# Attention-value matmul grouping on the tensor engine, and a share of the first batch's operand split moved from GpSimd to ScalarE

A Trainium2 kernel in raw Bass, reviewed for correctness before it was run.

## The reference

~~~python
import numpy as np
import jax
import jax.numpy as jnp
def _softmax(x, axis=-1):
    return jax.nn.softmax(x, axis=axis)
def _gelu(x):
    return jax.nn.gelu(x, approximate=True)
def _silu(x):
    return jax.nn.silu(x)
def _sigmoid(x):
    return jax.nn.sigmoid(x)
def _layernorm(x, axis=-1, eps=1e-05):
    m = jnp.mean(x, axis=axis, keepdims=True)
    v = jnp.var(x, axis=axis, keepdims=True)
    return (x - m) / jnp.sqrt(v + eps)
def _scatter_add(tgt, idx, src, axis=0):
    return tgt.at[idx].add(src)
def _segment_sum(src, seg, n):
    return jax.ops.segment_sum(src, seg, n)
kernel_name = 'mk_sandwich_d1_jaxref_r4_3bc11c'
def setup_inputs(seed: int=0):
    np.random.seed(seed)
    _w = jnp.asarray
    def _L0_attn_setup():
        import jax, jax.numpy as jnp
        import numpy as np
        D_MODEL = 256
        N_HEADS = 16
        HEAD_DIM = D_MODEL // N_HEADS
        def _rope(x):
            B = x.shape[0]
            half = HEAD_DIM // 2
            theta = 1.0 / 10000.0 ** (jnp.arange(0, HEAD_DIM, 2, dtype=jnp.float32) / HEAD_DIM)
            pos = jnp.arange(B, dtype=jnp.float32)
            ang = pos[:, None] * theta[None, :]
            ang2 = jnp.concatenate([ang, ang], axis=-1)
            cos = jnp.cos(ang2)[:, None, None, :]
            sin = jnp.sin(ang2)[:, None, None, :]
            neg_half = jnp.concatenate([x[..., :half], -x[..., half:]], axis=-1)
            return x * cos + neg_half * sin
        key = jax.random.key(seed)
        k_x, k_q, k_k, k_v = jax.random.split(key, 4)
        B, S = (4, 512)
        scale = 1.0 / np.sqrt(D_MODEL)
        x = jax.random.normal(k_x, (B, S, D_MODEL), dtype=jnp.float32)
        Wq = jax.random.normal(k_q, (D_MODEL, D_MODEL), dtype=jnp.float32) * scale
        Wk = jax.random.normal(k_k, (D_MODEL, D_MODEL), dtype=jnp.float32) * scale
        Wv = jax.random.normal(k_v, (D_MODEL, D_MODEL), dtype=jnp.float32) * scale
        return {'x': x, 'Wq': Wq, 'Wk': Wk, 'Wv': Wv}
    _L0_attn_in = _L0_attn_setup()
    def _L0_ffn_setup():
        import jax, jax.numpy as jnp
        import numpy as np
        B, S, D, F, E = (1, 256, 256, 1024, 8)
        EPS = 1e-05
        def _sublayer(xs, g, b, W1e, b1e, W2e, b2e):
            mu = jnp.mean(xs, axis=-1, keepdims=True)
            var = jnp.mean(jnp.square(xs - mu), axis=-1, keepdims=True)
            h = (xs - mu) * jax.lax.rsqrt(var + EPS) * g + b
            return xs + jax.nn.relu(h @ W1e.T + b1e) @ W2e.T + b2e
        key = jax.random.key(seed)
        ks = jax.random.split(key, 4)
        x = jax.random.normal(ks[0], (B, S, D), jnp.float32)
        centroids = jax.random.normal(ks[1], (E, D), jnp.float32) * 0.1
        gamma = jnp.ones((E, D), jnp.float32)
        beta = jnp.zeros((E, D), jnp.float32)
        W1 = jax.random.normal(ks[2], (E, F, D), jnp.float32) * 0.02
        b1 = jnp.zeros((E, F), jnp.float32)
        W2 = jax.random.normal(ks[3], (E, D, F), jnp.float32) * 0.02
        b2 = jnp.zeros((E, D), jnp.float32)
        return {'x': x, 'centroids': centroids, 'gamma': gamma, 'beta': beta, 'W1': W1, 'b1': b1, 'W2': W2, 'b2': b2}
    _L0_ffn_in = _L0_ffn_setup()
    _d = {'L0_attn_x': _L0_attn_in['x'], 'L0_attn_Wq': _L0_attn_in['Wq'], 'L0_attn_Wk': _L0_attn_in['Wk'], 'L0_attn_Wv': _L0_attn_in['Wv'], 'L0_ffn_centroids': _L0_ffn_in['centroids'], 'L0_ffn_gamma': _L0_ffn_in['gamma'], 'L0_ffn_beta': _L0_ffn_in['beta'], 'L0_ffn_W1': _L0_ffn_in['W1'], 'L0_ffn_b1': _L0_ffn_in['b1'], 'L0_ffn_W2': _L0_ffn_in['W2'], 'L0_ffn_b2': _L0_ffn_in['b2']}
    _x0 = _d['L0_attn_x']
    _d['L0_attn_x'] = jax.random.normal(jax.random.fold_in(jax.random.key(seed), 1), (8, 512, 256), dtype=_x0.dtype)
    del _x0
    return _d
def reference(L0_attn_x, L0_attn_Wq, L0_attn_Wk, L0_attn_Wv, L0_ffn_centroids, L0_ffn_gamma, L0_ffn_beta, L0_ffn_W1, L0_ffn_b1, L0_ffn_W2, L0_ffn_b2):
    def _L0_attn_ref(x, Wq, Wk, Wv):
        import jax, jax.numpy as jnp
        import numpy as np
        D_MODEL = 256
        N_HEADS = 16
        HEAD_DIM = D_MODEL // N_HEADS
        def _rope(x):
            B = x.shape[0]
            half = HEAD_DIM // 2
            theta = 1.0 / 10000.0 ** (jnp.arange(0, HEAD_DIM, 2, dtype=jnp.float32) / HEAD_DIM)
            pos = jnp.arange(B, dtype=jnp.float32)
            ang = pos[:, None] * theta[None, :]
            ang2 = jnp.concatenate([ang, ang], axis=-1)
            cos = jnp.cos(ang2)[:, None, None, :]
            sin = jnp.sin(ang2)[:, None, None, :]
            neg_half = jnp.concatenate([x[..., :half], -x[..., half:]], axis=-1)
            return x * cos + neg_half * sin
        B, S, D = x.shape
        q = (x @ Wq.T).reshape(B, S, N_HEADS, HEAD_DIM)
        k = (x @ Wk.T).reshape(B, S, N_HEADS, HEAD_DIM)
        v = (x @ Wv.T).reshape(B, S, N_HEADS, HEAD_DIM)
        q = _rope(q)
        k = _rope(k)
        q = q.transpose(0, 2, 1, 3)
        k = k.transpose(0, 2, 1, 3)
        v = v.transpose(0, 2, 1, 3)
        scores = jnp.einsum('bhqd,bhkd->bhqk', q, k) / np.sqrt(HEAD_DIM)
        weights = jax.nn.softmax(scores, axis=-1)
        out = jnp.einsum('bhqk,bhkd->bhqd', weights, v)
        return out.transpose(0, 2, 1, 3).reshape(B, S, D)
    def _L0_ffn_ref(x, centroids, gamma, beta, W1, b1, W2, b2):
        import jax, jax.numpy as jnp
        import numpy as np
        B, S, D, F, E = (1, 256, 256, 1024, 8)
        EPS = 1e-05
        def _sublayer(xs, g, b, W1e, b1e, W2e, b2e):
            mu = jnp.mean(xs, axis=-1, keepdims=True)
            var = jnp.mean(jnp.square(xs - mu), axis=-1, keepdims=True)
            h = (xs - mu) * jax.lax.rsqrt(var + EPS) * g + b
            return xs + jax.nn.relu(h @ W1e.T + b1e) @ W2e.T + b2e
        feats = x.reshape(-1, x.shape[-1])
        scores = jax.lax.stop_gradient(feats @ centroids.T)
        expert = jnp.argmax(scores, axis=1)
        onehot = jax.nn.one_hot(expert, E, dtype=feats.dtype)
        alpha = jax.nn.sigmoid(jnp.sum(feats * centroids[expert], axis=-1, keepdims=True))
        ys = jax.vmap(_sublayer, in_axes=(None, 0, 0, 0, 0, 0, 0))(feats, gamma, beta, W1, b1, W2, b2)
        y = jnp.einsum('te,etd->td', onehot, ys)
        out = alpha * y + (1.0 - alpha) * feats
        return out.reshape(x.shape)
    x = L0_attn_x
    x = x + _layernorm(_L0_attn_ref(_layernorm(x, axis=-1), L0_attn_Wq, L0_attn_Wk, L0_attn_Wv), axis=-1)
    x = x + _layernorm(_L0_ffn_ref(_layernorm(x, axis=-1), L0_ffn_centroids, L0_ffn_gamma, L0_ffn_beta, L0_ffn_W1, L0_ffn_b1, L0_ffn_W2, L0_ffn_b2), axis=-1)
    return x
_drawn_inputs = setup_inputs
def setup_inputs(seed=0):
    import zlib
    import numpy as np
    out = dict(_drawn_inputs(seed))
    spreads = {'L0_ffn_gamma': (1.0, 0.6),
     'L0_ffn_beta': (0.0, 0.8),
     'L0_ffn_b1': (0.0, 0.49),
     'L0_ffn_b2': (0.0, 0.1)}
    factors = {}
    for name, (base, spread) in spreads.items():
        noise = np.random.default_rng([zlib.crc32(name.encode()), seed]).standard_normal(out[name].shape)
        drawn = base * np.exp(spread * noise) if base else spread * noise
        out[name] = jnp.asarray(drawn.astype(out[name].dtype))
    for name, factor in factors.items():
        out[name] = (out[name] * factor).astype(out[name].dtype)
    return out
~~~

## The kernel before

This version passed the check below.

Parts that the change does not touch are left out, as marked.

~~~python
from contextlib import ExitStack
import numpy as np
import concourse.bass as bass
from concourse import mybir
from concourse.alu_op_type import AluOpType as ALU
ACT = mybir.ActivationFunctionType
F32 = mybir.dt.float32
BF16 = mybir.dt.bfloat16
I32 = mybir.dt.int32
U32 = mybir.dt.uint32
AX = mybir.AxisListType.X
P = 128
EPS = 1e-5
BATCHES, SEQ, DIM = 8, 512, 256
HEADS, HEAD = 16, 16
CHUNKS = DIM // P
TILES = SEQ // P
GROUPS = 4
UNIT_HEADS = HEADS // GROUPS
UNITS = BATCHES * GROUPS
TOKENS = BATCHES * SEQ
TOKEN_TILES = TOKENS // P
EXPERTS, HIDDEN = 8, 1024
BLOCKS = HIDDEN // P
SLOTS = (TOKENS - EXPERTS) // P + EXPERTS
ROW = 2 * DIM
SKIP = 2 * TOKENS
Q_PARTS = (0, 0, 1, 1, 0, 2)
K_PARTS = (0, 1, 0, 1, 2, 0)
STACK = len(Q_PARTS) * HEAD
MAX_PARTS = 3
FULL = STACK + MAX_PARTS
C_IDENT, C_BELOW, C_ROPE, C_COUNT, C_PART, C_END = 0, P, 2 * P, 2 * P + BATCHES, 3 * P + BATCHES, 3 * P + BATCHES + 1
RING = 6
AHEAD = 4
LOOPED = (SLOTS - AHEAD) // RING * RING
PEELED = SLOTS - LOOPED
FILLS = 4
LOADS = 6
def wait(eng, sem, value):
    if not isinstance(value, int) or value > 0:
        eng.wait_ge(sem, value)
def wait_alone(eng, sem, value, passed):
    eng.wait_ge(sem, value).then_inc(passed, 1)
def build(nc, x, wqt, wkt, wvt, cent, cent_t, gamma_t, beta_t, w1t, b1_t, w2t, b2, consts, minus_ones, out):
    ctx = ExitStack()
    with ctx:
        def sb(name, shape, dt=F32):
            return ctx.enter_context(nc.sbuf_tensor(name, shape, dt))
        def sem(name):
            return ctx.enter_context(nc.semaphore(name))
        def dram(name, shape, dt=F32):
            return nc.dram_tensor(name, shape, dt, kind="Internal").ap()
# ... lines 54 to 64 left out
        normedT = sb("normedT", [P, CHUNKS, SEQ])
        parts = sb("parts", [P, 4, MAX_PARTS, SEQ], BF16)
        rest = sb("rest", [P, 2, SEQ])
        QUARTER = HEADS * SEQ
        store = sb("store", [P, 4, QUARTER])
        stacks = store[:, 0:2, :].bitcast(BF16).rearrange("p a (k h n) -> p a k h n", k=2, h=HEADS)
        QS, KS = stacks[:, :, 0], stacks[:, :, 1]
        probs = store[:, 2:4, :].rearrange("p u (h t q) -> p u h t q", h=UNIT_HEADS, t=TILES)
        values = sb("values", [P, 2, TILES, HEADS, 32])
        row_max = sb("row_max", [P, 2, UNIT_HEADS * TILES])
        max_parts = sb("max_parts", [UNIT_HEADS * TILES, 2, MAX_PARTS, P], BF16)
        max_rest = sb("max_rest", [UNIT_HEADS * TILES, 2, P])
        outT = sb("outT", [P, SEQ])
        attn = sb("attn", [P, 2, TILES, DIM])
        inv_sum = sb("inv_sum", [P, TILES, UNIT_HEADS])
        rows = sb("rows", [P, TILES, ROW])
        featsT = normedT
# ... lines 82 to 87 left out
        score_bank = [ctx.enter_context(nc.psum_tensor(f"score_bank{i}", [P, SEQ], F32)) for i in range(3)]
        keyed_bank = [ctx.enter_context(nc.psum_tensor(f"keyed_bank{i}", [P, SEQ], F32)) for i in range(2)]
        value_bank = ctx.enter_context(nc.psum_tensor("value_bank", [P, SEQ], F32))
        misc = [ctx.enter_context(nc.psum_tensor(f"misc{i}", [P, SEQ], F32)) for i in range(2)]
# ... lines 92 to 187 left out
        NPAR = 2 * CHUNKS + BLOCKS
# ... lines 189 to 247 left out
        def sp_parts_out(sp, b, par, half):
            for kind in (0, 1):
                job = 2 * half + kind
                sp.wait_ge(s_part3, 4 * b + job + 1)
                sp.dma_start(parts_dram[par, job].rearrange("k p n -> p k n"),
                             parts[:, job]).then_inc(s_parts_out[half], 16)
        def sp_stack(sp, b, par, half, kinds=(0, 1)):
            wait(sp, s_keyed, 64 * (b - 1) if not isinstance(b, int) else max(0, 64 * (b - 1)))
            sp.wait_ge(s_parts_out[half], 32 * (b + 1))
            for kind in kinds:
                stack, order = ((QS, Q_PARTS), (KS, K_PARTS))[kind]
                for blk, part in enumerate(order):
                    src = parts_dram[par, 2 * half + kind, part].rearrange("(h d) n -> d h n", d=HEAD)
                    sp.dma_start(stack[blk * HEAD:(blk + 1) * HEAD, par, half * 8:half * 8 + 8, :],
                                 src).then_inc(s_stack[half], 16)
        def sp_max_out(sp, b, group):
            k = group % 2
            sp.wait_ge(s_m3, 4 * b + group + 1)
            sp.dma_start(max_dram[k].rearrange("m r n -> r m n"), max_parts[:, k]).then_inc(s_m_out[k], 16)
        def sp_max_rows(sp, b, group, par):
            k = group % 2
            sp.wait_ge(s_m_out[k], (2 * b + group // 2 + 1) * 16)
            rows_of = QS[STACK:FULL, par, 4 * group:4 * group + 4, :].rearrange("m h (t q) -> m (h t) q", t=TILES)
            sp.dma_start(rows_of, max_dram[k]).then_inc(s_m_row[k], 16)
# ... lines 272 to 274 left out
        def sp_weights(sp, tile, src, e):
            sp.dma_start(tile[:, e], src[e]).then_inc(s_weights, 16)
        def sp_batch(sp, b, par, first=False, last=False):
            if not last:
                sp_load_x(sp, b + 1)
# ... lines 280 to 301 left out
            if last:
                sp.wait_ge(s_pv, 4 * b)
                sp.dma_start(cent_all, cent.partition_broadcast(P)).then_inc(s_par, 16)
                sp.wait_ge(s_keyed, 64 * b + 32)
# ... lines 306 to 314 left out
        def _(sp):
# ... lines 316 to 336 left out
            for e in (5, 7):
                sp_weights(sp, w2, w2t, e)
            sp.wait_ge(s_pv, UNITS - 1)
            for e in range(4):
                sp_weights(sp, w1, w1t, e)
            sp.wait_ge(s_pv, UNITS)
            for e in range(4, 8):
                sp_weights(sp, w1, w1t, e)
# ... lines 345 to 348 left out
        def score_place(i):
            if i == 4 * UNIT_HEADS - 1:
                return 1, 2
            return i % 3, (4, 2, 4)[i] if i < 3 else 3
        def pe_normed_t(c):
            for t in range(TILES):
                last = nc.tensor.transpose(misc[c][:, t * P:(t + 1) * P], x_in[:, t, c * P:(c + 1) * P], ident)
            last.then_inc(s_nT_ps, 1)
        def pe_project(bank, weight, half, chunks=range(CHUNKS)):
            for c in chunks:
                last = nc.tensor.matmul(misc[bank][:], weight[:, c, half * P:(half + 1) * P], normedT[:, c, :],
                                        start=(c == 0), stop=(c == CHUNKS - 1))
            if c == CHUNKS - 1:
                last.then_inc(s_qk_ps, 1)
        def pe_values(bank, pair, which=range(2)):
            for i in which:
                t = 2 * pair + i
                for c in range(CHUNKS):
                    last = nc.tensor.matmul(misc[bank][:, i * DIM:(i + 1) * DIM], normedT[:, c, t * P:(t + 1) * P],
                                            wv[:, c, :], start=(c == 0), stop=(c == CHUNKS - 1))
            if i == 1:
                last.then_inc(s_v_ps, 1)
        def pe_max_t(bank, k):
            nc.tensor.transpose(misc[bank][0:UNIT_HEADS * TILES, 0:P], row_max[:, k, :], ident).then_inc(s_mT_ps, 1)
        def pe_out_t(bank):
            for t in range(TILES):
                last = nc.tensor.transpose(misc[bank][:, t * P:(t + 1) * P], outT[:, t * P:(t + 1) * P], ident)
            last.then_inc(s_out_ps, 1)
        def pe_feats_t(c):
            for t in range(TILES):
                last = nc.tensor.transpose(misc[c][:, t * P:(t + 1) * P], rows[:, t, c * P:(c + 1) * P], ident)
            last.then_inc(s_fT_ps, 1)
        def pe_expert_scores():
            for c in range(CHUNKS):
                last = nc.tensor.matmul(misc[0][0:EXPERTS, :], centT[:, c, :], featsT[:, c, :],
                                        start=(c == 0), stop=(c == CHUNKS - 1))
            last.then_inc(s_sc_ps, 1)
        def pe_expert_scores_t():
            for t in range(TILES):
                last = nc.tensor.transpose(misc[0][:, t * P:(t + 1) * P], scoreT[:, t * P:(t + 1) * P], ident)
            last.then_inc(s_scT_ps, 1)
        def pe_score(pe, tile_no, i, par, group):
            head, t = 4 * group + i // TILES, i % TILES
            bank, back = score_place(i)
            wait(pe, s_rowmax, tile_no - back + 1)
            nc.tensor.matmul(score_bank[bank][:], QS[0:STACK, par, head, t * P:(t + 1) * P],
                             KS[0:STACK, par, head, :], start=True, stop=True).then_inc(s_score, 1)
        def pe_keyed(pe, tile_no, i, par, group):
            head, t = 4 * group + i // TILES, i % TILES
            wait(pe, s_exp, tile_no - 1)
            nc.tensor.matmul(keyed_bank[i % 2][:], KS[0:FULL, par, head, t * P:(t + 1) * P],
                             QS[0:FULL, par, head, :], start=True, stop=True).then_inc(s_keyed, 1)
        def pe_values_sum(t, j, k, par, group):
            return nc.tensor.matmul(value_bank[32 * j:32 * j + 32, :], values[:, par, t, 4 * group + j, :],
                                    probs[:, k, j, t, :], start=(t == 0), stop=(t == TILES - 1),
                                    tile_position=(0, 32 * j))
        def pe_unit_start(pe, b, group, par, scoring):
            v = 4 * b + group
            pe.wait_ge(s_m_row[group % 2], (2 * b + group // 2 + 1) * 16)
            if scoring:
                half_b = b if group < 2 else b + 1
                pe.wait_ge(s_stack[1 if group < 2 else 0], 192 * (half_b + 1))
        def pe_slot(pe, b, par, s, first=False, last=False):
            g, j = s // 4, s % 4
            u = 4 * b + g
            scoring = not (last and g >= 2)
            v_par, v_group = (par, g + 2) if g < 2 else (1 - par, g - 2)
            if j == 0:
                pe_unit_start(pe, b, g, par, scoring)
            w_par, w_group = (par, g - 1) if g else (1 - par, 3)
            for c in range(TILES):
                i = TILES * j + c
                if scoring:
                    pe_score(pe, 16 * (u + 2) + i, i, v_par, v_group)
                pe_keyed(pe, 16 * u + i, i, par, g)
                pe_jobs(pe, b, par, s, c, first, last)
                if first and g == 0:
                    continue
                for head in ((), (), (0, 1), (2, 3))[c] if j == 0 else (c,):
                    if j == 0 and head == 0:
                        wait(pe, s_outT, u - 1)
                    done = pe_values_sum(j, head, (g + 1) % 2, w_par, w_group)
            if j == 3 and not (first and g == 0):
                done.then_inc(s_pv, 1)
        def pe_max_job(pe, b, group, bank):
            pe.wait_ge(s_rowmax, 16 * (4 * b + group + 1))
            pe_max_t(bank, group % 2)
        def pe_out_job(pe, w, bank):
            pe.wait_ge(s_outT, w + 1)
            pe_out_t(bank)
        def pe_jobs(pe, b, par, s, c, first, last):
            at = (s, c)
            if at == (0, 2):
                pe_max_job(pe, b, 1, 0)
            if at == (1, 0) and not first:
                wait(pe, s_attn, 4 * b - 2)
                pe_out_job(pe, 4 * b - 2, 1)
            if at == (2, 2) and not last:
                pe.wait_ge(s_normed, TILES * (b + 2))
                pe.wait_ge(s_mrest, 4 * b + 2)
                pe_normed_t(0)
            if at == (2, 3) and not last:
                if first:
                    pe.wait_ge(s_v, 2)
                else:
                    pe.wait_ge(s_attn, 4 * b - 1)
                pe_normed_t(1)
# ... lines 456 to 465 left out
            if at == (4, 2):
                if last:
                    pe.wait_ge(s_mrest, 4 * b + 2)
                else:
                    pe.wait_ge(s_rest, 4 * (b + 1) + 1)
                pe_max_job(pe, b, 2, 0)
            if at == (5, 0) and not first:
                if last:
                    pe.wait_ge(s_attn, 4 * b - 1)
                else:
                    pe.wait_ge(s_rest, 4 * (b + 1) + 2)
                pe_out_job(pe, 4 * b - 1, 1)
            if at == (6, 0) and not last:
# ... lines 479 to 482 left out
            if at == (6, 2) and not last:
                if first:
                    pe.wait_ge(s_rest, 6)
                else:
                    pe.wait_ge(s_attn, 4 * b)
# ... lines 488 to 490 left out
            if at == (7, 2) and not last:
                pe.wait_ge(s_rest, 4 * (b + 1) + 3)
                pe_values(0, 0, (0,))
            if at == (7, 3) and not last:
                pe_values(0, 0, (1,))
            if at == (8, 2):
                if last:
                    pe.wait_ge(s_attn, 4 * b)
                else:
                    pe.wait_ge(s_rest, 4 * (b + 1) + 4)
                pe_max_job(pe, b, 3, 1)
            if at == (9, 0):
# ... lines 503 to 559 left out
        def pe_slot_step(pe, r, k):
# ... lines 561 to 565 left out
            if not known or n + 2 < SLOTS:
                pe_tok_t(pe, n + 2, k % 2)
            else:
                pe.wait_ge(s_y, n - 1)
            pe_second(pe, n, k % 2, expert)
        @block.tensor
        def _(pe):
            pe.wait_ge(s_const, 16 * LOADS)
# ... lines 574 to 579 left out
            pe_project(1, wk, 0)
            pe.wait_ge(s_rest, 1)
            pe_project(0, wq, 1)
            pe.wait_ge(s_rest, 2)
            pe_project(1, wk, 1)
            pe.wait_ge(s_rest, 3)
            pe_values(0, 0)
            pe.wait_ge(s_rest, 4)
            pe_values(1, 1)
            for v in range(2):
                pe.wait_ge(s_stack[0], 192)
                for i in range(16):
                    pe_score(pe, 16 * v + i, i, 0, v)
                if v == 0:
                    pe.wait_ge(s_v, 1)
                    pe_max_job(pe, 0, 0, 0)
            pe.wait_ge(s_mrest, 1)
            for s in range(16):
                pe_slot(pe, 0, 0, s, first=True)
            pe.wait_ge(s_mrest, 5)
            with pe.Fori(0, 3) as r:
                for k in range(2):
                    for s in range(16):
                        pe_slot(pe, r * 2 + 1 + k, 1 - k, s)
            for s in range(16):
                pe_slot(pe, 7, 1, s, last=True)
            pe.wait_ge(s_attn, UNITS - 2)
            pe_out_job(pe, UNITS - 2, 1)
            pe.wait_ge(s_exp, 16 * UNITS)
            for t in range(TILES):
                for head in range(UNIT_HEADS):
                    done = pe_values_sum(t, head, 1, 1, 3)
            done.then_inc(s_pv, 1)
            pe.wait_ge(s_scores, BATCHES - 1)
            pe_out_job(pe, UNITS - 1, 0)
            pe.wait_ge(s_feats, TILES * BATCHES)
            pe_feats_t(0)
            pe_feats_t(1)
            pe.wait_ge(s_fT, 2 * BATCHES)
            pe_expert_scores()
            pe.wait_ge(s_sc, BATCHES)
            pe_expert_scores_t()
            pe.wait_ge(s_counted, 1)
            nc.tensor.matmul(score_bank[0][:, 0:EXPERTS], cst[:, C_BELOW:C_BELOW + P], running[:, :, TOKEN_TILES - 1],
                             start=True, stop=True)
            nc.tensor.matmul(score_bank[0][:, EXPERTS:2 * EXPERTS], ones, running[:, :, TOKEN_TILES - 1],
                             start=True, stop=True).then_inc(s_totals, 1)
            pe.wait_ge(s_hot, 1)
            pe.wait_ge(s_hot_act, 2)
            for t in range(TOKEN_TILES):
                pe.wait_ge(s_place, t + 1)
                last = nc.tensor.matmul(score_bank[1][:, 0:3 * SLOTS], place_hot[:, t, :],
                                        slot_hot[:, t].rearrange("p m s -> p (m s)"),
                                        start=(t == 0), stop=(t == TOKEN_TILES - 1))
# ... lines 634 to 642 left out
            for k in range(PEELED):
                pe_slot_step(pe, LOOPED // RING, k)
        def act_normalise(which, t, dst, src, done):
            nc.scalar.activation(dst, src, ACT.Identity, bias=shift[:, which, t:t + 1],
                                 scale=rstd[:, which, t:t + 1]).then_inc(done, 1)
        def act_normed(act, b, t):
            if t == 0:
                act.wait_ge(s_scale[0], b + 1)
            act_normalise(0, t, x_in[:, t, :], x_in[:, t, :], s_normed)
        def act_attn_normed(act, b, par, t):
            if t == 0:
                act.wait_ge(s_scale[1], b + 1)
                wait(act, s_rows, 16 * b)
            act_normalise(1, t, rows[:, t, DIM:ROW], attn[:, par, t, :], s_attn_n)
        def act_feats(act, b, t):
            if t == 0:
                act.wait_ge(s_scale[2], b + 1)
            act_normalise(2, t, rows[:, t, 0:DIM], rows[:, t, DIM:ROW], s_feats)
        def act_normed_t(act, b, c):
            act.wait_ge(s_nT_ps, 2 * b + c + 1)
            nc.scalar.activation(normedT[:, c, :], misc[c][:], ACT.Copy).then_inc(s_nT, 1)
        def act_part(act, b, job, bank):
            wait(act, s_parts_out[job // 2], 32 * b)
            wait_alone(act, s_qk_ps, 4 * b + job + 1, s_passed)
            scale = cst[:, bass.ds(C_ROPE + b, 1)] if job % 2 == 0 else 1.0
            nc.scalar.activation(parts[:, job, 0, :], misc[bank][:], ACT.Copy if job % 2 else ACT.Identity,
                                 scale=scale).then_inc(s_part1, 1)
        def act_values(act, b, par, pair, bank):
            act.wait_ge(s_v_ps, 2 * b + pair + 1)
            if pair == 0:
                wait(act, s_pv, 4 * (b - 1) if not isinstance(b, int) else max(0, 4 * (b - 1)))
            src = misc[bank][:].rearrange("p (t h d) -> p t h d", t=2, d=HEAD)
            nc.scalar.activation(values[:, par, 2 * pair:2 * pair + 2, :, 0:HEAD], src,
                                 ACT.Copy).then_inc(s_v, 1)
        def act_out(act, w):
            act.wait_ge(s_pv, w + 1)
            nc.scalar.activation(outT[:], value_bank[:], ACT.Copy).then_inc(s_outT, 1)
        def act_feats_t(act, b, c):
            act.wait_ge(s_fT_ps, 2 * b + c + 1)
            nc.scalar.activation(featsT[:, c, :], misc[c][:], ACT.Copy).then_inc(s_fT, 1)
        def act_scores(act, b):
            act.wait_ge(s_sc_ps, b + 1)
            nc.scalar.activation(scoreT[0:EXPERTS, :], misc[0][0:EXPERTS, :], ACT.Copy).then_inc(s_sc, 1)
        def act_scores_t(act, b):
            wait_alone(act, s_scT_ps, b + 1, s_passed)
            nc.scalar.activation(scores[:, bass.ds(b * TILES, TILES), :],
                                 misc[0][:].rearrange("p (t k) -> p t k", t=TILES)[:, :, 0:EXPERTS],
                                 ACT.Copy).then_inc(s_scores, 1)
        def act_slot(act, b, par, s, first=False, last=False):
            g, j = s // 4, s % 4
            u = 4 * b + g
            if j == 0:
                wait(act, s_pv, u - 1)
            for c in range(TILES):
                i = TILES * j + c
                act.wait_ge(s_keyed, 16 * u + i + 1)
                nc.scalar.activation(probs[:, g % 2, j, c, :], keyed_bank[i % 2][:], ACT.Exp).then_inc(s_exp, 1)
                act_jobs(act, b, par, s, c, first, last)
        def act_jobs(act, b, par, s, c, first, last):
# ... lines 702 to 704 left out
            if not last:
# ... lines 706 to 709 left out
                if at in ((3, 3), (4, 1), (6, 2), (7, 0)):
                    job = {3: 0, 4: 1, 6: 2, 7: 3}[s]
                    act_part(act, b + 1, job, job % 2)
                if at in ((8, 1), (10, 2)):
                    pair = int(s == 10)
# ... lines 715 to 743 left out
        def act_slot_step(act, r, k):
            known = isinstance(r, int)
            n, ring, _ = slot_at(r, k, 1)
            if not known or n < SLOTS:
                act_hidden(act, n, (k + 1) % 2, ring)
            n, ring, _ = slot_at(r, k, 2)
            if not known or n < SLOTS:
                act_tok_t(act, n, k % 2, ring)
            n, ring, _ = slot_at(r, k, 3)
            if not known or n < SLOTS:
                act_minus(act, n, ring)
        @block.scalar
        def _(act):
            act.wait_ge(s_const, 16 * LOADS)
            for t in range(TILES):
                act_normed(act, 0, t)
            for c in range(CHUNKS):
                act_normed_t(act, 0, c)
            for job in range(4):
                act_part(act, 0, job, job % 2)
            for pair in range(2):
                act_values(act, 0, 0, pair, pair)
            for half in range(2):
                sp_stack(act, 0, 0, half, (1,))
            for s in range(16):
                act_slot(act, 0, 0, s, first=True)
            with act.Fori(0, 3) as r:
                for k in range(2):
                    for s in range(16):
                        act_slot(act, r * 2 + 1 + k, 1 - k, s)
            for s in range(16):
                act_slot(act, 7, 1, s, last=True)
            act_out(act, UNITS - 2)
            act.wait_ge(s_out_ps, UNITS - 1)
            act_out(act, UNITS - 1)
            for t in range(TILES):
                act_attn_normed(act, BATCHES - 1, 1, t)
            for t in range(TILES):
                act_feats(act, BATCHES - 1, t)
# ... lines 783 to 787 left out
            nc.scalar.activation(slot_hot[:, :, 0, :], slot_eq, ACT.Identity,
                                 scale=cst[:, C_PART:C_PART + 1]).then_inc(s_hot_act, 1)
            nc.scalar.activation(slot_hot[:, :, 2, :], slot_eq, ACT.Copy).then_inc(s_hot_act, 1)
            for n in range(2):
                act_minus(act, n, n)
# ... lines 793 to 798 left out
            for k in range(PEELED):
                act_slot_step(act, LOOPED // RING, k)
        def dve_stats(which, t, src, done):
            nc.vector.bn_stats(stats[:, which, t, :], src).then_inc(done, 1)
        def dve_moments(dve, which, b, stats_done, done):
            wait_alone(dve, stats_done, TILES * (b + 1), s_passed)
            for t in range(TILES):
                nc.vector.bn_aggr(moments[:, which, t, :], stats[:, which, t, :]).then_inc(done, 1)
        def dve_rest(dve, b, job, bank):
            dve.wait_ge(s_part1, 4 * b + job + 1)
            wait(dve, s_part3, 4 * b + job - 1)
            if job % 2 == 0:
                nc.vector.scalar_tensor_tensor(rest[:, job % 2, :], misc[bank][:], cst[:, bass.ds(C_ROPE + b, 1)],
                                               parts[:, job, 0, :], ALU.mult, ALU.subtract).then_inc(s_rest, 1)
            else:
                nc.vector.tensor_tensor(rest[:, job % 2, :], misc[bank][:], parts[:, job, 0, :],
                                        ALU.subtract).then_inc(s_rest, 1)
        def dve_max_part(dve, v, k, bank):
            dve.wait_ge(s_mT_ps, v + 1)
            wait(dve, s_m_out[k], (v - k) * 8)
            nc.vector.tensor_copy(max_parts[:, k, 0, :], misc[bank][0:UNIT_HEADS * TILES, 0:P]).then_inc(s_m1, 1)
        def dve_max_rest(dve, v, k, bank):
            dve.wait_ge(s_m1, v + 1)
            nc.vector.tensor_tensor(max_rest[:, k, :], misc[bank][0:UNIT_HEADS * TILES, 0:P],
                                    max_parts[:, k, 0, :], ALU.subtract).then_inc(s_mrest, 1)
        def dve_inv(dve, w, bank):
            dve.wait_ge(s_out_ps, w + 1)
            src = misc[bank][:].rearrange("p (t h d) -> p t h d", t=TILES, d=32)
            nc.vector.reciprocal(inv_sum[:], src[:, :, :, HEAD]).then_inc(s_inv, 1)
        def dve_attn(dve, w, bank, par, group):
            dve.wait_ge(s_inv, w + 1)
            src = misc[bank][:].rearrange("p (t h d) -> p t h d", t=TILES, d=32)[:, :, :, 0:HEAD]
# ... lines 831 to 833 left out
        def dve_rowmax(dve, tile_no, i, k):
            dve.wait_ge(s_score, tile_no + 1)
            nc.vector.reduce_max(row_max[:, k, i:i + 1], score_bank[score_place(i)[0]][:], AX).then_inc(s_rowmax, 1)
        def dve_slot(dve, b, par, s, first=False, last=False):
            g, j = s // 4, s % 4
            u = 4 * b + g
# ... lines 840 to 886 left out
        def dve_route(dve):
            V = nc.vector
# ... lines 889 to 951 left out
        def dve_features(dve, n, ring, round_1, k):
# ... lines 953 to 955 left out
            nc.vector.scalar_tensor_tensor(product, got[:, ring, 0:DIM], 1.0,
                                           cent_all[:, bass.ds(e, 1), :].rearrange("p o d -> p (o d)"),
                                           ALU.mult, ALU.mult, accum_out=dot[:, ring:ring + 1]).then_inc(s_dot, 1)
            wait_alone(dve, s_gst, n + 1, s_passed)
            nc.vector.bn_aggr(slot_mom[:, 0, k, :], slot_stats[:, 0, k, :]).then_inc(s_gmom, 1)
        def dve_alpha(dve, n, ring):
# ... lines 962 to 966 left out
        def dve_finish(dve, n, ring, k):
# ... lines 968 to 977 left out
            nc.vector.bn_stats(slot_stats[:, 1, k, :], mixed[:, k, :]).then_inc(s_mst, 1)
            wait_alone(dve, s_mst, n + 1, s_passed)
            nc.vector.bn_aggr(slot_mom[:, 1, k, :], slot_stats[:, 1, k, :]).then_inc(s_mmom, 1)
        def dve_tok(dve, n, ring, k):
# ... lines 982 to 1015 left out
        def _(dve):
# ... lines 1017 to 1035 left out
            for s in range(16):
                dve_slot(dve, 7, 1, s, last=True)
            for w, bank in ((UNITS - 2, 1), (UNITS - 1, 0)):
                dve.wait_ge(s_attn, w)
# ... lines 1040 to 1062 left out
                dve_slot_step(dve, 0, k)
            with dve.Fori(1, LOOPED // RING) as r:
                for k in range(RING):
                    dve_slot_step(dve, r, k)
            for k in range(PEELED):
                dve_slot_step(dve, LOOPED // RING, k)
            dve_new(dve, SLOTS - 1, (SLOTS - 1) % RING, (SLOTS - 1) % 2)
        def pool_scale(pool, which, b, moments_done, steps):
            wait_alone(pool, moments_done, TILES * (b + 1), s_passed)
            nc.gpsimd.tensor_scalar(rstd[:, which, :], moments[:, which, :, 1], EPS, None,
                                    ALU.add).then_inc(s_pool, 1)
            nc.gpsimd.tensor_scalar(shift[:, which, :], moments[:, which, :, 0], -1.0, None,
                                    ALU.mult).then_inc(s_pool, 1)
            pool.wait_ge(s_pool, steps + 2)
            nc.gpsimd.tensor_tensor(rstd[:, which, :], rstd[:, which, :], half_neg[:], ALU.pow).then_inc(s_pool, 1)
            pool.wait_ge(s_pool, steps + 3)
            nc.gpsimd.tensor_tensor(shift[:, which, :], shift[:, which, :], rstd[:, which, :],
                                    ALU.mult).then_inc(s_scale[which], 1)
        def pool_parts(pool, b, job):
            wait_alone(pool, s_rest, 4 * b + job + 1, s_passed)
            nc.gpsimd.tensor_copy(parts[:, job, 1, :], rest[:, job % 2, :]).then_inc(s_part2, 1)
            pool.wait_ge(s_part2, 4 * b + job + 1)
            nc.gpsimd.tensor_tensor(parts[:, job, 2, :], rest[:, job % 2, :], parts[:, job, 1, :],
                                    ALU.subtract).then_inc(s_part3, 1)
        def pool_max_parts(pool, v, k):
            wait_alone(pool, s_mrest, v + 1, s_passed)
            nc.gpsimd.tensor_copy(max_parts[:, k, 1, :], max_rest[:, k, :]).then_inc(s_m2, 1)
            pool.wait_ge(s_m2, v + 1)
            nc.gpsimd.tensor_tensor(max_parts[:, k, 2, :], max_rest[:, k, :], max_parts[:, k, 1, :],
                                    ALU.subtract).then_inc(s_m3, 1)
        def pool_residual(pool, b):
            pool.wait_ge(s_res, 16 * (b + 1))
            for t in range(TILES):
                pool.wait_ge(s_attn_n, TILES * b + t + 1)
                nc.gpsimd.tensor_tensor(rows[:, t, DIM:ROW], rows[:, t, DIM:ROW], x_res[:, t, :],
                                        ALU.add).then_inc(s_x1, 1)
        def pool_batch(pool, b, par, first=False, last=False):
            steps = 3 + 3 * b + (6 * (b - 1) if not first else 0)
            if not last:
                pool_scale(pool, 0, b + 1, s_xmom, steps)
                steps = steps + 3
            pool_max_parts(pool, 4 * b + 1, 1)
            if not last:
                pool_parts(pool, b + 1, 0)
                pool_parts(pool, b + 1, 1)
            pool_max_parts(pool, 4 * b + 2, 0)
            if not first:
                pool_scale(pool, 1, b - 1, s_amom, steps)
            if not last:
                pool_parts(pool, b + 1, 2)
                pool_parts(pool, b + 1, 3)
            if not first:
                pool_residual(pool, b - 1)
# ... lines 1116 to 1121 left out
        def pool_gather(pool, n, ring):
            wait_alone(pool, s_prep, 2 * n + 2, s_passed)
            nc.gpsimd.indirect_dma_start(
                out=got[:, ring, :], out_offset=None, in_=rows_dram,
                in_offset=bass.IndirectOffsetOnAxis(ap=index_now[:, ring, 0:1].bitcast(U32), axis=0),
                bounds_check=TOKENS - 1, oob_is_err=False).then_inc(s_gather[ring], 16)
        def pool_slot_rstd(pool, which, k, step, done):
            nc.gpsimd.tensor_scalar(slot_rstd[:, which, k:k + 1], slot_mom[:, which, k, 1:2], EPS, None,
                                    ALU.add).then_inc(s_chain, 1)
            pool.wait_ge(s_chain, step)
            nc.gpsimd.tensor_tensor(slot_rstd[:, which, k:k + 1], slot_rstd[:, which, k:k + 1], half_neg[:, 0:1],
                                    ALU.pow).then_inc(done, 1)
        def pool_scatter(pool, n, ring):
            wait_alone(pool, s_new, n + 1, s_passed)
            nc.gpsimd.indirect_dma_start(
                out=out_rows, out_offset=bass.IndirectOffsetOnAxis(ap=index_now[:, ring, 1:2].bitcast(U32), axis=0),
                in_=new_rows[:, ring, :], in_offset=None,
                bounds_check=TOKENS - 1, oob_is_err=False).then_inc(s_scatter[ring], 16)
        def pool_slot_step(pool, r, k):
            known = isinstance(r, int)
# ... lines 1142 to 1147 left out
            if not known or m < SLOTS:
                wait_alone(pool, s_gmom, m + 1, s_passed)
                pool_slot_rstd(pool, 0, (k + 1) % 2, step, s_grstd)
                step = step + 1
            elif j > SLOTS - 3:
                step = step - (j - (SLOTS - 3))
            if not known or j > 0:
                pool_scatter(pool, r * RING + (k - 1), (k - 1) % RING)
            wait_alone(pool, s_mmom, j + 1, s_passed)
            pool_slot_rstd(pool, 1, k % 2, step, s_mrstd)
        @block.gpsimd
        def _(pool):
            nc.gpsimd.memset(half_neg[:], -0.5).then_inc(s_fill, 1)
            nc.gpsimd.memset(values[:, :, :, :, HEAD:HEAD + 1], 1.0).then_inc(s_fill, 1)
            nc.gpsimd.memset(values[:, :, :, :, HEAD + 1:32], 0.0).then_inc(s_fill, 1)
            nc.gpsimd.memset(scoreT[:], 0.0).then_inc(s_fill, 1)
            pool.wait_ge(s_fill, FILLS)
            pool_scale(pool, 0, 0, s_xmom, 0)
            for job in range(4):
                pool_parts(pool, 0, job)
            pool_max_parts(pool, 0, 0)
            pool_batch(pool, 0, 0, first=True)
            with pool.Fori(0, 3) as r:
                pool_batch(pool, r * 2 + 1, 1)
                pool_batch(pool, r * 2 + 2, 0)
            pool_batch(pool, 7, 1, last=True)
            steps = 3 + 3 * 7 + 6 * 7
            pool_scale(pool, 1, 7, s_amom, steps)
            pool_residual(pool, 7)
            pool_scale(pool, 2, 7, s_x1mom, steps + 3)
            pool.wait_ge(s_slot_eq, 1)
            nc.gpsimd.tensor_tensor(slot_hot[:, :, 1, :], slot_eq,
                                    count[:, 0:TOKEN_TILES].unsqueeze(2).broadcast_to([P, TOKEN_TILES, SLOTS]),
                                    ALU.mult).then_inc(s_hot, 1)
            pool.wait_ge(s_rows, 16 * BATCHES)
            pool.wait_ge(s_index, 1)
            for n in range(4):
                pool_gather(pool, n, n)
            for n in range(3):
                wait_alone(pool, s_gmom, n + 1, s_passed)
                pool_slot_rstd(pool, 0, n % 2, n + 1, s_grstd)
            for k in range(RING):
# ... lines 1190 to 1196 left out
def table():
# ... lines 1198 to 1202 left out
    for b in range(BATCHES):
        angle = (np.float32(b) * theta.astype(np.float32)).astype(np.float64)
        factor = np.concatenate([np.cos(angle) + np.sin(angle), np.cos(angle) - np.sin(angle)])
        t[:, C_ROPE + b] = np.tile(factor * factor / np.sqrt(HEAD), P // HEAD)
    t[:, C_COUNT:C_COUNT + P] = np.arange(P)
    t[:, C_PART] = np.arange(P)
    return t
def kernel(L0_attn_x, L0_attn_Wq, L0_attn_Wk, L0_attn_Wv, L0_ffn_centroids, L0_ffn_gamma, L0_ffn_beta,
           L0_ffn_W1, L0_ffn_b1, L0_ffn_W2, L0_ffn_b2):
# ... lines 1212 to 1216 left out
    E, C = EXPERTS, CHUNKS
# ... lines 1218 to 1232 left out
    args = [nc.dram_tensor(name, a.shape, mybir.dt.from_np(a.dtype), kind="ExternalInput").ap() for name, a in arrays.items()]
    out = nc.dram_tensor("out", (BATCHES, SEQ, DIM), F32, kind="ExternalOutput").ap()
# ... lines 1235 to 1238 left out
~~~

## The change

The four heads' attention-value matmuls of one key tile are issued back to back, so that their four 32-column tiles of the array can run together instead of being scattered over the score and keyed matmuls. `VALUES_AT` picks the step of each slot where the group goes. In the prologue, where ScalarE has spare time, the bf16 copy that forms the second part of each batch-0 projection moves from GpSimd to ScalarE. GpSimd then only forms the third part, which shortens the serial chain before the first scores.

~~~diff
--- before.py
+++ after.py
@@ -31,8 +31,9 @@
 MAX_PARTS = 3
 FULL = STACK + MAX_PARTS
 C_IDENT, C_BELOW, C_ROPE, C_COUNT, C_PART, C_END = 0, P, 2 * P, 2 * P + BATCHES, 3 * P + BATCHES, 3 * P + BATCHES + 1
 RING = 6
+VALUES_AT = (3, 2, 1, 1)
 AHEAD = 4
 LOOPED = (SLOTS - AHEAD) // RING * RING
 PEELED = SLOTS - LOOPED
 FILLS = 4
@@ -397,12 +398,14 @@
             head, t = 4 * group + i // TILES, i % TILES
             wait(pe, s_exp, tile_no - 1)
             nc.tensor.matmul(keyed_bank[i % 2][:], KS[0:FULL, par, head, t * P:(t + 1) * P],
                              QS[0:FULL, par, head, :], start=True, stop=True).then_inc(s_keyed, 1)
-        def pe_values_sum(t, j, k, par, group):
-            return nc.tensor.matmul(value_bank[32 * j:32 * j + 32, :], values[:, par, t, 4 * group + j, :],
-                                    probs[:, k, j, t, :], start=(t == 0), stop=(t == TILES - 1),
-                                    tile_position=(0, 32 * j))
+        def pe_values_sum(t, k, par, group):
+            for j in range(UNIT_HEADS):
+                last = nc.tensor.matmul(value_bank[32 * j:32 * j + 32, :], values[:, par, t, 4 * group + j, :],
+                                        probs[:, k, j, t, :], start=(t == 0), stop=(t == TILES - 1),
+                                        tile_position=(0, 32 * j))
+            return last
         def pe_unit_start(pe, b, group, par, scoring):
             v = 4 * b + group
             pe.wait_ge(s_m_row[group % 2], (2 * b + group // 2 + 1) * 16)
             if scoring:
@@ -421,16 +424,14 @@
                 if scoring:
                     pe_score(pe, 16 * (u + 2) + i, i, v_par, v_group)
                 pe_keyed(pe, 16 * u + i, i, par, g)
                 pe_jobs(pe, b, par, s, c, first, last)
-                if first and g == 0:
-                    continue
-                for head in ((), (), (0, 1), (2, 3))[c] if j == 0 else (c,):
-                    if j == 0 and head == 0:
+                if c == VALUES_AT[j] and not (first and g == 0):
+                    if j == 0:
                         wait(pe, s_outT, u - 1)
-                    done = pe_values_sum(j, head, (g + 1) % 2, w_par, w_group)
-            if j == 3 and not (first and g == 0):
-                done.then_inc(s_pv, 1)
+                    done = pe_values_sum(j, (g + 1) % 2, w_par, w_group)
+                    if j == TILES - 1:
+                        done.then_inc(s_pv, 1)
         def pe_max_job(pe, b, group, bank):
             pe.wait_ge(s_rowmax, 16 * (4 * b + group + 1))
             pe_max_t(bank, group % 2)
         def pe_out_job(pe, w, bank):
@@ -606,10 +607,9 @@
             pe.wait_ge(s_attn, UNITS - 2)
             pe_out_job(pe, UNITS - 2, 1)
             pe.wait_ge(s_exp, 16 * UNITS)
             for t in range(TILES):
-                for head in range(UNIT_HEADS):
-                    done = pe_values_sum(t, head, 1, 1, 3)
+                done = pe_values_sum(t, 1, 1, 3)
             done.then_inc(s_pv, 1)
             pe.wait_ge(s_scores, BATCHES - 1)
             pe_out_job(pe, UNITS - 1, 0)
             pe.wait_ge(s_feats, TILES * BATCHES)
@@ -666,8 +666,11 @@
             wait_alone(act, s_qk_ps, 4 * b + job + 1, s_passed)
             scale = cst[:, bass.ds(C_ROPE + b, 1)] if job % 2 == 0 else 1.0
             nc.scalar.activation(parts[:, job, 0, :], misc[bank][:], ACT.Copy if job % 2 else ACT.Identity,
                                  scale=scale).then_inc(s_part1, 1)
+        def act_part2(act, b, job):
+            act.wait_ge(s_rest, 4 * b + job + 1)
+            nc.scalar.activation(parts[:, job, 1, :], rest[:, job % 2, :], ACT.Copy).then_inc(s_part2, 1)
         def act_values(act, b, par, pair, bank):
             act.wait_ge(s_v_ps, 2 * b + pair + 1)
             if pair == 0:
                 wait(act, s_pv, 4 * (b - 1) if not isinstance(b, int) else max(0, 4 * (b - 1)))
@@ -758,10 +761,13 @@
             for t in range(TILES):
                 act_normed(act, 0, t)
             for c in range(CHUNKS):
                 act_normed_t(act, 0, c)
-            for job in range(4):
+            act_part(act, 0, 0, 0)
+            for job in range(1, 4):
                 act_part(act, 0, job, job % 2)
+                act_part2(act, 0, job - 1)
+            act_part2(act, 0, 3)
             for pair in range(2):
                 act_values(act, 0, 0, pair, pair)
             for half in range(2):
                 sp_stack(act, 0, 0, half, (1,))
@@ -1077,11 +1083,12 @@
             nc.gpsimd.tensor_tensor(rstd[:, which, :], rstd[:, which, :], half_neg[:], ALU.pow).then_inc(s_pool, 1)
             pool.wait_ge(s_pool, steps + 3)
             nc.gpsimd.tensor_tensor(shift[:, which, :], shift[:, which, :], rstd[:, which, :],
                                     ALU.mult).then_inc(s_scale[which], 1)
-        def pool_parts(pool, b, job):
-            wait_alone(pool, s_rest, 4 * b + job + 1, s_passed)
-            nc.gpsimd.tensor_copy(parts[:, job, 1, :], rest[:, job % 2, :]).then_inc(s_part2, 1)
+        def pool_parts(pool, b, job, both=True):
+            if both:
+                wait_alone(pool, s_rest, 4 * b + job + 1, s_passed)
+                nc.gpsimd.tensor_copy(parts[:, job, 1, :], rest[:, job % 2, :]).then_inc(s_part2, 1)
             pool.wait_ge(s_part2, 4 * b + job + 1)
             nc.gpsimd.tensor_tensor(parts[:, job, 2, :], rest[:, job % 2, :], parts[:, job, 1, :],
                                     ALU.subtract).then_inc(s_part3, 1)
         def pool_max_parts(pool, v, k):
@@ -1163,9 +1170,9 @@
             nc.gpsimd.memset(scoreT[:], 0.0).then_inc(s_fill, 1)
             pool.wait_ge(s_fill, FILLS)
             pool_scale(pool, 0, 0, s_xmom, 0)
             for job in range(4):
-                pool_parts(pool, 0, job)
+                pool_parts(pool, 0, job, both=False)
             pool_max_parts(pool, 0, 0)
             pool_batch(pool, 0, 0, first=True)
             with pool.Fori(0, 3) as r:
                 pool_batch(pool, r * 2 + 1, 1)
~~~

## The check

The check is the build for the chip, then a run in the instruction-level simulator with its race detector on. The run must end, and the outputs must be finite and agree with the reference within bounds. The ways it can end:

A. it passes
B. a data race: two accesses to the same memory (SBUF, PSUM or DRAM) that nothing orders, a PSUM bank conflict among them
C. a semaphore race: a wait that different increments can meet, or an increment or clear that is not ordered with a wait and can change what the wait sees
D. deadlock or hang: instructions wait on each other for ever, whether the build finds the cycle, the simulator stops, or the run times out
E. NaN or inf turns up in an output or on the way
F. wrong values: finite, but they differ from the reference by more than the check allows
G. a read of memory that was never written or still holds another tile's data, or an access out of bounds
H. the build refuses the kernel: no space, an operand or instruction that the hardware rules do not allow, or a check of the builder such as low-precision accumulation
I. the chip stops the program with an error

## The review, before the run

**`probs`, read by the value sums.** Slot j of unit u reads tile t=j of unit u-1, written by ScalarE. All 16 exps of that unit need `s_exp` ≥ 16u. `pe_keyed` waits for `tile_no - 1` = 16u+i-1.
- The earliest group is slot 0, c=3, where i=3, so `s_exp` ≥ 16u+2 already holds.
- Slots 1 to 3 come later still.
- Indices match the writer: `probs[:, g % 2, j, c, :]` is head, tile, and the reader uses `probs[:, k, j, t, :]` with k=(g+1)%2.
- The tail call `pe_values_sum(t, 1, 1, 3)` keeps the old k, parity and group, behind `s_exp` ≥ 16·UNITS.

**`value_bank`.** The t=0 matmuls restart each quadrant, so ScalarE must have copied unit u-2 out. `wait(pe, s_outT, u - 1)` still precedes the first of them, now at c=3 rather than c=2. The four outputs start at partitions 0, 32, 64 and 96. The Trainium skill's PSUM page makes zero regions per bank and quadrant, so one head's start cannot clear another's sum. Within a quadrant the order is still t=0..3.

**`s_pv`.** There is one increment per unit, on head 3 of t=3, now at slot 3, c=1 instead of c=3. `VALUES_AT` gives each j exactly one c, so it is neither missed nor doubled. Consumers that see it earlier:
- `act_slot` waits for u-1 before rewriting `probs`; unit u-2's last read is the incrementing matmul.
- `act_values` waits for 4(b-1), the last unit that read this parity of `values`.
- The SP wait for 4b with b=7 covers unit 27, the last reader of `values` parity 0.
- The w1 loads wait for 31 and 32. Reuse of `probs` half 0 and then half 1 is inferred from sizes, and fits units 30 and 31.
- The stacks are guarded by `s_keyed` where that is shown, not by `s_pv`.

**Progress on PE.** The only wait that moved goes one step later. ScalarE's copy out had to be reachable with keyed tiles 0..2 issued, so issuing tile 3 first cannot close a cycle. `s_pv` comes earlier, which only relaxes the others.

**Batch-0 split, counted.** ScalarE runs part(0), part(1), part2(0), part(2), part2(1), part(3), part2(2), part2(3).
- part2(0) needs `s_rest` ≥ 1: DVE needs only `s_part1` ≥ 1.
- part(2) needs the third projection: PE needs `s_rest` ≥ 1.
- part2(1) needs `s_rest` ≥ 2: DVE needs `s_part1` ≥ 2.
- rest(2) needs `s_part1` ≥ 3 and `s_part3` ≥ 1, the latter from part2(0).
- part(3) needs `s_rest` ≥ 2 on PE.
- rest(3) needs `s_part1` ≥ 4 and `s_part3` ≥ 2, the latter from part2(1).
- part2(2) and part2(3) follow.

Every wait is met by work already issued. Holding part(1) behind part2(0) would have been slower, and the skewed order avoids that.

**`rest` reuse.** ScalarE and GpSimd both read `rest[:, job % 2]`. DVE overwrites it after `s_part3` reaches job-1. That increment follows the `s_part2` wait, hence ScalarE's read. GpSimd's read is ordered after DVE's write through ScalarE. SP already relies on such a chain: it reads part 0 after waiting on `s_part3` alone.

**`s_part2`, the place that deserves the least trust.** It now has two incrementing engines.
- ScalarE supplies 1..4, and GpSimd waits for each of 1, 2, 3, 4 in `pool_parts(..., both=False)`.
- GpSimd's own first increment, the fifth, comes in `pool_batch`, after its wait for 4. It cannot mix with ScalarE's.
- Batch b then waits for 4b+job+1 as before: batch 1, job 0 waits for 5 = 4+1.
- Dropping `wait_alone` there removes four increments of `s_passed`, on which no shown code waits.

**Operands and numerics.** The ScalarE Copy of fp32 SBUF into bf16 SBUF has the same output form as `act_part`. The third part subtracts whatever was stored, so the split stays consistent. No shape changes, and no new unwritten memory is read.

The rest of the doubt lies in omitted DVE and ScalarE job lines, which this change does not edit.

Chances: A 90%, B 3%, C 2%, D 2%, E 0.5%, F 1%, G 0.5%, H 0.5%, I 0.5%.

Forecast: A

## The result

The version passed the check.

## Which parts matter

Each of these was run through the same check:

- the change without its part at lines 1081 to 1167 (from `def pool_parts(pool, b, job):`) of the kernel before: failed with a data race ("RaceCondition: Single-core race (core 0) / WRITE(parts) without proper synchronization with prior op WRITE(parts) which is Pool instruction #14, but this WRITE is only synchronized with Pool instructions through #13. / Prior Instruction I-8993 :  PL TensorCopy out=[dt.bfloat16@parts_set+512:[[6144, 128], [1, 512]]] in=[dt.float32@rest_set:[[1024, 128], [1, 512]]]  update:S[s_part2]++1")

## Why

**Handover of part 1 in batch 0.** This is the one place where a run decides. `act_part2` makes ScalarE the writer of `parts[:, job, 1, :]`. GpSimd must therefore stop writing it, which `pool_parts(pool, 0, job, both=False)` does for all four jobs.

With the change to `pool_parts` and its batch-0 calls left out, the check failed with a data race on `parts`. The prior operation it names is a Pool TensorCopy into `parts_set+512`, reading `rest_set` at offset 0, with `update:S[s_part2]++1`. One part holds 512 elements, so offset 512 is job 0, part 1.

That Pool copy waits only for `s_rest`, and ScalarE's copy also waits only for `s_rest`, so neither waits for the other. The message does not print the later write. ScalarE's copy is the other writer the change adds. The same slip would also have counted `s_part2` twice per job, but the detector stopped on the race.

**What orders part 1 now.**
- DVE writes `rest` and raises `s_rest`. ScalarE waits with `act.wait_ge(s_rest, 4 * b + job + 1)`, writes part 1 and raises `s_part2`. GpSimd waits with `pool.wait_ge(s_part2, 4 * b + job + 1)`, reads both and raises `s_part3`.
- DVE rewrites a `rest` half only after `wait(dve, s_part3, 4 * b + job - 1)`. For job 2 that is 1, and the first `s_part3` already follows ScalarE's read.
- GpSimd overwrites part 1 in batch 1 only after `s_rest`. That follows `s_part1`, which follows ScalarE's `wait(act, s_parts_out[job // 2], 32 * b)`. The batch-0 DMAs have finished reading by then.

**`s_part2` with two incrementing engines.** ScalarE supplies 1 to 4, and GpSimd waits for each of them in order. GpSimd's first own increment is the fifth, later in its program than the wait for 4. No printed wait on it can be met by the wrong engine's increment.

**Order on ScalarE.** `act_part2(act, 0, job - 1)` follows `act_part` of the next job. If part2 of a job stood in front of `act_part` of that same job, ScalarE would wait for `s_rest`, while DVE waits for the `s_part1` that ScalarE has yet to raise. That would hang (not run).

**`value_bank`.** The t=0 group restarts all four quadrants. `wait(pe, s_outT, u - 1)` stands before head 0 of that group, so the copy of unit u-2 out of the bank is done. Without the wait, PE could write a bank that ScalarE is still reading, unless the omitted ScalarE job lines already put that copy before the exps that `pe_keyed` waits for (not run). Each head keeps its own 32 partitions, and its four tiles still come in the order t=0..3.

**`probs`.** Slot 0 reads tile 0 of all heads of unit u-1, whose last exp is index 12, count 16u-3. At c=3 the wait in `pe_keyed` has already required 16u+2. Slot 3 needs count 16u and comes later still.

**`s_pv`.** It rises once per unit, on the last matmul of the group at j=3. `VALUES_AT = (3, 2, 1, 1)` gives each j one c in 0..3. An entry of 4 would never match and that group would be lost; in the last place, `s_pv` would stop rising inside the slots (not run).

**Not settled.** No run leaves out the regrouping of the value sums, so its safety rests on the pass and on the lines above. No timing is shown, so the expected gain is open too.

## On a chip

Whether the four 32-column matmuls really overlap, and what that gains, is not shown by the pass; the Trainium skill's TensorE page reports such overlap and completion in program order, which supports one `s_pv` increment on the last matmul. Its PSUM page says different column tiles may write disjoint partitions of one bank at the same time, so the regrouping should be legal on the chip, but no chip run is shown.

## The review in hindsight

The forecast was right. The deciding step was to name `s_part2` as the place of least trust and count it: ScalarE supplies 1 to 4, GpSimd's own first increment is the fifth. The run with the GpSimd half left out failed in that same handover.

One gap is real. The review treated the handover as a question of semaphore counts and of `rest` reuse, and gave `parts[:, job, 1, :]` no entry of its own as a buffer with two possible writers. The failed run shows the write against write as the first symptom. The batch-1 overwrite by GpSimd, ordered through `s_parts_out`, `s_part1` and `s_rest`, was not traced either. Both are closed by printed lines, so the conclusion stands.

## What to carry to other kernels

When a write moves from one engine to another, check that the old writer is switched off in exactly the trips where the new one runs; with the old writer left on here, the check reported a write-write race on the buffer. Then count the shared completion semaphore across the point where the writer changes, and check that no wait can be met by a different set of increments than the one it is meant for. Where the consumer dropped its direct wait on the source, follow the chain through the new writer for every buffer it still reads.
